# A change to a kernel

A Trainium2 kernel in raw Bass. Each change is traced through the code before it is run; then its result is given, and at the end why.

## The inputs

From the reference program:

~~~python
kernel_name = 'mk_decoder_preln_d2_seqx_r8_73dbb5'
~~~

The reference program's inputs, by name, type and shape:

~~~text
x: float32 [16, 56, 256]
ctx_2048: float32 [16, 1500, 256]
mask_BxSx4224_bf0: bool [16, 56, 528]
L0_attn_W_qkv: float32 [8192, 256]
L0_attn_W_z: float32 [4096, 256]
L0_attn_W_b: float32 [32, 256]
L0_attn_W_a: float32 [32, 256]
L0_attn_conv_w: float32 [8192, 4]
L0_attn_dt_bias: float32 [32]
L0_attn_A_log: float32 [32]
L0_attn_norm_w: float32 [128]
L0_attn_W_out: float32 [256, 4096]
L0_xattn_wq: float32 [256, 256]
L0_xattn_wk: float32 [256, 256]
L0_xattn_wv: float32 [256, 256]
L0_xattn_wo: float32 [256, 256]
L0_ffn_gate_w: float32 [8, 256]
L0_ffn_w1: float32 [8, 512, 256]
L0_ffn_w2: float32 [8, 256, 512]
L0_ffn_w3: float32 [8, 512, 256]
L1_attn_Wq: float32 [256, 256]
L1_attn_bq: float32 [256]
L1_attn_Wk: float32 [128, 256]
L1_attn_bk: float32 [128]
L1_attn_Wv: float32 [128, 256]
L1_attn_bv: float32 [128]
L1_attn_Wo: float32 [256, 256]
L1_attn_bo: float32 [256]
L1_attn_rand_matrix: float32 [8, 16]
L1_xattn_Wq: float32 [256, 2048]
L1_xattn_Wk: float32 [256, 512]
L1_xattn_Wv: float32 [256, 512]
L1_xattn_Wo: float32 [2048, 256]
L1_xattn_q_norm_w: float32 [128]
L1_xattn_k_norm_w: float32 [128]
L1_ffn_W_r: float32 [8, 256]
L1_ffn_b_r: float32 [8]
L1_ffn_W1: float32 [1024, 256]
L1_ffn_b1: float32 [1024]
L1_ffn_W2: float32 [256, 1024]
L1_ffn_b2: float32 [256]
L1_ffn_A1: float32 [8, 8, 256]
L1_ffn_B1: float32 [8, 1024, 8]
L1_ffn_A2: float32 [8, 8, 1024]
L1_ffn_B2: float32 [8, 256, 8]
~~~

## The kernel

This version passes the check below. Parts that the changes do not touch are left out, as marked.

~~~python
from collections import namedtuple
from contextlib import ExitStack
import numpy as np
import concourse.bass as bass
from concourse import mybir
F32 = mybir.dt.float32
F32R = mybir.dt.float32r
ALU = mybir.AluOpType
ACT = mybir.ActivationFunctionType
AX = mybir.AxisListType
BATCH, SEQ, HID = 16, 56, 256
PAIRS = BATCH // 2
PT = 2 * SEQ
TOK = BATCH * SEQ
HALF = TOK // 2
HPAIRS = PAIRS // 2
CC = HID // 128
BANK = 512
SPLIT_TERMS = ((0, 0), (0, 1), (1, 0))
NK, DK, NV, KC = 16, 128, 32, 4
VPK = NV // NK
GROUPS = 4
GK = NK // GROUPS
GV = GK * VPK
SYS = PAIRS * GV
UNITS = PAIRS * GV // 4
BLK = SEQ // 2
CTX, KT = 1500, 125
NKT = CTX // KT
KS = 500
# ... lines 31 to 37 stand in the diff
AF = AD // 2
QKH = AH + AHKV
XH, XKV, XD = 16, 4, 128
XG = XH // XKV
GDN_BATCHES = 3
class Shared:
    pass
def sb(nc, ctx, name, shape, dt=F32):
    return ctx.enter_context(nc.sbuf_tensor(f"{name}_sb", list(shape), dt))
def pb(nc, ctx, name, banks):
    return ctx.enter_context(nc.psum_tensor(name, [128, banks, BANK], F32))
# ... lines 49 to 52 left out
def sems(nc, ctx, tag, names, pairs="", slots=""):
    ctx.callback(nc.all_engine_barrier)
    found = [sem(nc, ctx, f"{tag}_{n}") for n in names.split()]
    found += [[sem(nc, ctx, f"{tag}_{n}{j}") for j in range(2)] for n in pairs.split()]
    found += [[sem(nc, ctx, f"{tag}_{n}{j}") for j in range(ContextValues.SLOTS)] for n in slots.split()]
    return namedtuple("Semaphores", f"{names} {pairs} {slots}")(*found)
def load_constants(nc, k, t):
    with ExitStack() as ctx:
        s = sems(nc, ctx, "init", "loaded filled")
        block = ctx.enter_context(nc.Block())
        @block.sync
        def _(sp):
            sp.dma_start(k.x[:], t["x"].rearrange("(p q) d -> q p d", q=PT)).then_inc(s.loaded, 16)
            sp.dma_start(k.ident[:], t["ident"]).then_inc(s.loaded, 16)
            sp.wait_ge(s.loaded, 32)
        @block.gpsimd
        def _(pool):
            nc.gpsimd.memset(k.ones[:], 1.0).then_inc(s.filled, 1)
            nc.gpsimd.memset(k.minus_half[:], -0.5).then_inc(s.filled, 1)
            nc.gpsimd.memset(k.half[:], 0.5).then_inc(s.filled, 1)
            nc.gpsimd.memset(k.eps6[:], 1e-6).then_inc(s.filled, 1)
            pool.wait_ge(s.filled, 4)
def store_result(nc, k, out):
    with ExitStack() as ctx:
        s = sems(nc, ctx, "end", "stored")
        block = ctx.enter_context(nc.Block())
        @block.sync
        def _(sp):
            sp.dma_start(out.rearrange("(p q) d -> q p d", q=PT), k.x[:]).then_inc(s.stored, 16)
            sp.wait_ge(s.stored, 16)
def layernorm(nc, k, tag, loads, early=(), keep=None):
    with ExitStack() as ctx:
# ... lines 85 to 88 left out
        xn = keep if keep is not None else sb(nc, ctx, f"{tag}_xn", [PT, PAIRS, HID])
        ps = pb(nc, ctx, f"{tag}_ps", 4)
        s = sems(nc, ctx, tag, "loaded stats meanvar var_ready rstd_ready xn_ready turned copied")
        block = ctx.enter_context(nc.Block())
        @block.sync
        def _(sp):
            for dst, src in loads:
                sp.dma_start(dst, src).then_inc(s.loaded, 16)
            for dst, src, landed in early:
                sp.dma_start(dst, src).then_inc(landed, 16)
            sp.wait_ge(s.loaded, 16 * len(loads))
        @block.vector
        def _(dve):
# ... lines 102 to 112 left out
            for b in (1, 3):
                dve.wait_ge(s.turned, b + 1)
                nc.vector.tensor_copy(k.xnT[:, b % CC, (b // CC) * HALF:(b // CC + 1) * HALF],
                                      ps[:, b, 0:HALF]).then_inc(s.copied, 1)
        @block.gpsimd
        def _(pool):
            pool.wait_ge(s.var_ready, 1)
            nc.gpsimd.tensor_tensor(rstd[:], vareps[:], k.minus_half[0:PT, 0:PAIRS], ALU.pow)\
                .then_inc(s.rstd_ready, 1)
        @block.tensor
        def _(pe):
            for b in range(4):
                pe.wait_ge(s.xn_ready, HPAIRS * (b // CC + 1))
                for p in range(HPAIRS):
                    last = nc.tensor.transpose(ps[:, b, p * PT:(p + 1) * PT],
                                               xn[:, (b // CC) * HPAIRS + p, (b % CC) * 128:(b % CC + 1) * 128],
                                               k.ident[0:PT, 0:PT])
                last.then_inc(s.turned, 1)
        @block.scalar
        def _(act):
            for b in (0, 2):
                act.wait_ge(s.turned, b + 1)
                nc.scalar.copy(k.xnT[:, b % CC, (b // CC) * HALF:(b // CC + 1) * HALF],
                               ps[:, b, 0:HALF]).then_inc(s.copied, 1)
def overlap_view(tensor, base, count, width):
    first = tensor[:, base, 0:width]
    return bass.AP(tensor=first.tensor, offset=first.offset, ap=[list(first.ap[0]), [1, count], [1, width]])
def gdn_gates(nc, k, t):
    with ExitStack() as ctx:
        wba = sb(nc, ctx, "gg_wba", [128, CC, 2 * NV])
        rows = sb(nc, ctx, "gg_rows", [PT, 2 * NV])
# ... lines 144 to 154 left out
        ps = pb(nc, ctx, "gg_ps", 1)
        s = sems(nc, ctx, "gg", "product expb onep a_ready absa expa lna rate dt_ready done")
        block = ctx.enter_context(nc.Block())
        psv = ps[0:PT, 0, :].rearrange("q (p n) -> q p n", p=PAIRS)
        @block.tensor
        def _(pe):
            for p in range(PAIRS):
                for c in range(CC):
                    last = nc.tensor.matmul(psv[:, p, :], k.xnT[:, c, p * PT:(p + 1) * PT], wba[:, c, :],
                                            start=(c == 0), stop=(c == CC - 1))
            last.then_inc(s.product, 1)
        @block.scalar
        def _(act):
            act.wait_ge(s.product, 1)
            nc.scalar.activation(exp_b[:], psv[:, :, 0:NV], ACT.Exp, scale=-1.0).then_inc(s.expb, 1)
            nc.scalar.activation(rate[:], rows[:, NV:2 * NV], ACT.Exp).then_inc(s.rate, 1)
            act.wait_ge(s.absa, 1)
            nc.scalar.activation(exp_a[:], absa[:], ACT.Exp, scale=-1.0).then_inc(s.expa, 1)
            act.wait_ge(s.expa, 1)
            nc.scalar.activation(ln_a[:], exp_a[:], ACT.Ln, bias=1.0).then_inc(s.lna, 1)
# ... lines 175 to 206 left out
    block = ctx.enter_context(nc.Block())
# ... lines 208 to 214 left out
    def _(sp):
        for h in range(GK):
            if h >= 2:
                sp.wait_ge(s.conv_done, 4 * (grp * GK + h - 1))
            sp.dma_start(w[:, h % 2, :], t["gdn_w"][grp * GK + h]).then_inc(s.w_in[h % 2], 16)
# ... lines 220 to 352 left out
class ContextValues:
    SLOTS = 3
    def __init__(self, nc, k, t, s, ctx, tag, ps, batch, tiles_before):
        self.nc, self.k, self.t, self.s, self.ps = nc, k, t, s, ps
        self.batch, self.before = batch, tiles_before
# ... lines 358 to 362 left out
    def load(self, act, y):
        if y >= self.SLOTS:
            act.wait_ge(self.s.v_ps, self.before + 2 * (y - self.SLOTS + 1))
        src = self.t["c_ctxT"][self.batch + y // (NKT // 2)]
        lo = y % (NKT // 2) * 2 * KT
        act.dma_start(self.raw[:, y % self.SLOTS], src[:, :, lo:lo + 256]).then_inc(self.s.v_raw[y % self.SLOTS], 16)
# ... lines 369 to 392 left out
def gdn_systems_and_solve(nc, k, t, grp, s, ctx):
# ... lines 394 to 399 left out
    ps = pb(nc, ctx, "gv_ps", 4)
    ps_v = pb(nc, ctx, "gv_psv", 2)
    made = ContextValues(nc, k, t, s, ctx, "gv", ps_v, grp * GDN_BATCHES, grp * (GDN_BATCHES * NKT))
    block = ctx.enter_context(nc.Block())
    flat = lambda x: x.rearrange("m b r c -> m b (r c)")
# ... lines 405 to 412 left out
    def _(sp):
# ... lines 414 to 416 left out
        for part in range(4):
# ... lines 418 to 420 left out
            for half in range(2):
                for b in range(2):
                    r0 = half * SEQ + b * BLK
# ... lines 424 to 437 left out
        for half in range(2):
            for b in range(2):
                r0 = half * SEQ + b * BLK
# ... lines 441 to 549 left out
    ps = pb(nc, ctx, "go_ps", 8)
    Y, R, W, O, T, OUT = (0, 1), (2, 3), 4, 5, 6, 7
    block = ctx.enter_context(nc.Block())
# ... lines 553 to 559 left out
    def _(sp):
        sp.dma_start(wo[:], t["gdn_wo"][grp]).then_inc(s.wo_in, 16)
# ... lines 562 to 712 left out
        k.after = sb(nc, ctx, "after", [PT, PT])
# ... lines 714 to 749 left out
        ps = pb(nc, ctx, "cp_ps", 8)
        s = sems(nc, ctx, "cp", "product even odd padded")
        block = ctx.enter_context(nc.Block())
        @block.gpsimd
        def _(pool):
            nc.gpsimd.memset(k.qP[:, :, :, SEQ:], 0.0).then_inc(s.padded, 1)
            pool.wait_ge(s.padded, 1)
# ... lines 757 to 788 left out
        def _(act):
            for n in range(0, 16, 2):
                evacuate(act, n, nc.scalar.copy, nc.scalar.mul)
        @block.vector
        def _(dve):
            for n in range(1, 16, 2):
                evacuate(dve, n, nc.vector.tensor_copy, nc.vector.tensor_scalar_mul)
def context_softmax(nc, k, t):
    KEYS = CTX + SEQ
    SPAN = KEYS // 4
    NT = NKT + 1
    QT = 4
    LATER = PAIRS - 2
    with ExitStack() as ctx:
# ... lines 803 to 815 left out
        block = ctx.enter_context(nc.Block())
# ... lines 817 to 819 left out
        def _(sp):
            for p in range(2, PAIRS):
                loads = list(context_loads(k, t, p))
                sp.wait_ge(s.scored, p - 1)
                for dst, src, landed in loads[0:2]:
                    sp.dma_start(dst, src).then_inc(landed, 16)
                sp.wait_ge(s.pv, p - 1)
                for dst, src, landed in loads[2:4]:
                    sp.dma_start(dst, src).then_inc(landed, 16)
        @block.tensor
        def _(pe):
            def scores(p, spans):
# ... lines 832 to 834 left out
                for i in spans:
                    lo, hi = i * SPAN, min((i + 1) * SPAN, CTX)
# ... lines 837 to 898 left out
        def copy_probs(eng, copy, p, r, copied):
            tiles = range(r * QT, min(r * QT + QT, NT))
# ... lines 901 to 946 left out
def add_projection(nc, k, tag, w, srcT, chunks, bias=None):
    with ExitStack() as ctx:
        ps = pb(nc, ctx, f"{tag}_ps", 8)
        s = sems(nc, ctx, tag, "product biased added")
        block = ctx.enter_context(nc.Block())
        @block.tensor
        def _(pe):
            for p in range(PAIRS):
                for c in range(chunks):
                    last = nc.tensor.matmul(ps[0:PT, p, 0:HID], srcT[:, c, p * PT:(p + 1) * PT], w[:, c, :],
                                            start=(c == 0), stop=(c == chunks - 1))
                last.then_inc(s.product, 1)
        @block.vector
        def _(dve):
            if bias is not None:
                nc.vector.tensor_tensor(k.x[:], k.x[:], bias.unsqueeze(1).broadcast_to([PT, PAIRS, HID]),
                                        ALU.add).then_inc(s.biased, 1)
                dve.wait_ge(s.biased, 1)
            for p in range(PAIRS):
                dve.wait_ge(s.product, p + 1)
                nc.vector.tensor_tensor(k.x[:, p, :], k.x[:, p, :], ps[0:PT, p, 0:HID], ALU.add)\
                    .then_inc(s.added, 1)
def context_attention(nc, k, t):
    with ExitStack() as ctx:
# ... lines 971 to 976 left out
        k.ca = sems(nc, ctx, "ca", "", pairs="t_in n_in")
        context_projections(nc, k, t)
        context_softmax(nc, k, t)
def route(nc, k, tag, norm_tag, weight, bias, experts=8, loads=(), awaited=None,
          pool_work=None, act_work=None, keep=None):
    N = PAIRS * experts
    with ExitStack() as ctx:
# ... lines 984 to 993 left out
        same = sb(nc, ctx, f"{tag}_same", [PT, N, experts])
        tie = sb(nc, ctx, f"{tag}_tie", [PT, N, experts])
        before = sb(nc, ctx, f"{tag}_before", [PT, N, experts])
# ... lines 997 to 999 left out
        layernorm(nc, k, norm_tag, operands, keep=keep)
        ps = pb(nc, ctx, f"{tag}_ps", 1)
        s = sems(nc, ctx, tag, "product ex chain")
        block = ctx.enter_context(nc.Block())
# ... lines 1004 to 1007 left out
        def _(sp):
            for dst, src, loaded in loads:
                sp.dma_start(dst, src).then_inc(loaded, 16)
            if awaited is not None:
                sp.wait_ge(*awaited)
# ... lines 1013 to 1015 left out
        def _(pe):
            for p in range(PAIRS):
                for c in range(CC):
                    last = nc.tensor.matmul(ps[0:PT, 0, p * experts:(p + 1) * experts],
                                            k.xnT[:, c, p * PT:(p + 1) * PT], w[:, c, :],
                                            start=(c == 0), stop=(c == CC - 1))
            last.then_inc(s.product, 1)
        @block.scalar
        def _(act):
            if act_work is not None:
                act_work(act)
            act.wait_ge(s.chain, 3)
            nc.scalar.activation(ex[:], shifted[:], ACT.Exp).then_inc(s.ex, 1)
        @block.vector
        def _(dve):
            count = [0]
            def wait_all():
                dve.wait_ge(s.chain, count[0])
# ... lines 1034 to 1055 left out
            wait_all()
            step(nc.vector.tensor_tensor(cube(more), over_e(k.prob), over_j(k.prob), ALU.is_gt))
            step(nc.vector.tensor_tensor(cube(same), over_e(k.prob), over_j(k.prob), ALU.is_equal))
            wait_all()
            step(nc.vector.tensor_tensor(cube(tie), cube(same), earlier[:]
                                         .rearrange("q (e j) -> q e j", e=experts).unsqueeze(1)
                                         .broadcast_to([PT, PAIRS, experts, experts]), ALU.mult))
            wait_all()
# ... lines 1064 to 1073 stand in the diff
        over = sb(nc, ctx, "es_over", [128, E0, ECUTS])
        tiles = sb(nc, ctx, "es_tiles", [128, E0])
        before = sb(nc, ctx, "es_before", [128, E0, E0])
        first = sb(nc, ctx, "es_first", [128, E0])
        end = sb(nc, ctx, "es_end", [128, E0])
        place = sb(nc, ctx, "es_place", [PT, PAIRS, E0])
        chosen = sb(nc, ctx, "es_chosen", [PT, 2, PAIRS, E0])
        slotf = sb(nc, ctx, "es_slotf", [PT, 2, PAIRS])
        passed = sb(nc, ctx, "es_passed", [128, ETILES, E0])
        expert = sb(nc, ctx, "es_expert", [128, ETILES])
        rowf = sb(nc, ctx, "es_rowf", [128, ETILES])
        weighed = sb(nc, ctx, "es_weighed", [PT, 2, PAIRS, E0])
# ... lines 1086 to 1098 stand in the diff
            nc.tensor.matmul(count, plan[0:PT, 0:128], picked[:], start=True, stop=False)
            for p in range(PAIRS):
                last = nc.tensor.matmul(count[:, p + 1:, :], k.ones[0:PT, :],
# ... lines 1102 to 1107 stand in the diff
            def step(ins):
                ins.then_inc(s.planned, 1)
                done[0] += 1
            def settled():
                dve.wait_ge(s.planned, done[0])
            nc.vector.memset(picked[:, PAIRS, :], 0.0).then_inc(s.picked, 1)
            nc.vector.tensor_scalar(picked[:, 0:PAIRS, :], k.rank[:], 1.5, None, ALU.is_lt).then_inc(s.picked, 2)
            for m in range(2):
# ... lines 1116 to 1121 left out
            dve.wait_ge(s.counted, 1)
# ... lines 1123 to 1141 left out
            nc.vector.tensor_copy(k.slots[:], slotf[:]).then_inc(s.slots, 1)
# ... lines 1143 to 1148 left out
            settled()
            step(nc.vector.tensor_scalar(rowf[:], expert[:], float(E0 - 1), 128.0, ALU.min, ALU.mult))
            settled()
            nc.vector.tensor_scalar(k.rows[:], rowf[:], PART, None, ALU.add).then_inc(s.rows, 1)
            step(nc.vector.tensor_tensor(total[:], wraw[:, 0, :], wraw[:, 1, :], ALU.add))
            settled()
            step(nc.vector.reciprocal(rtotal[:], total[:]))
            settled()
# ... lines 1157 to 1262 stand in the diff
                    nc.vector.tensor_copy(flat(xT[:, i % 2]), pt[:, i % 2, 0:HID]).then_inc(s.xT, 1)
                i = n - 1
                if 0 <= i < ETILES:
                    dve.wait_ge(s.gated, i + 1)
                    dve.wait_ge(s.upped, 2 * i + 2)
                    if i >= 2:
                        dve.wait_ge(s.downed, i - 1)
                    nc.vector.tensor_tensor(flat(hid[:, i % 2]), gate[:, i % 2, :], up[:, i % 2 * 2 + 1, :],
# ... lines 1271 to 1296 stand in the diff
        k.prob = sb(nc, ctx, "rs_prob", [PT, PAIRS, E0])
        k.rank = sb(nc, ctx, "rs_rank", [PT, PAIRS, E0])
        k.wchoice = sb(nc, ctx, "rs_wchoice", [PT, 2, PAIRS])
# ... lines 1300 to 1317 stand in the diff
    PI = float(np.float32(np.pi))
    TWO_PI_HI = 6.28125
    TWO_PI_LO = 2 * np.pi - TWO_PI_HI
    with ExitStack() as ctx:
        w = sb(nc, ctx, "fp_w", [128, CC, 512])
        brow = sb(nc, ctx, "fp_brow", [PT, 512])
        cos = sb(nc, ctx, "fp_cos", [PT, AD])
# ... lines 1325 to 1341 left out
        ps = pb(nc, ctx, "fp_ps", 8)
        made = ContextValues(nc, k, t, k.fv, ctx, "fp", ps[:, 2:4], GROUPS * GDN_BATCHES, 0)
        s = sems(nc, ctx, "fp", "loaded product biased chain ssqm norm rnorm turned copied feat argued ready sined")
        block = ctx.enter_context(nc.Block())
        by_pair = lambda x, p: x[:, p * QKH:(p + 1) * QKH, :].rearrange("q h d -> q (h d)")
        @block.sync
        def _(sp):
            for dst, name in ((k.wo, "f_wo"), (k.bo, "f_bo")):
                sp.dma_start(dst[:], t[name]).then_inc(s.loaded, 16)
            made.load_weights(sp)
            sp.wait_ge(s.loaded, 32)
        @block.tensor
        def _(pe):
# ... lines 1355 to 1364 left out
            for turn in range(PAIRS + 1):
                if turn < PAIRS:
                    if turn >= 2:
                        pe.wait_ge(s.copied, turn - 1)
# ... lines 1369 to 1372 left out
                    last.then_inc(s.turned, 1)
# ... lines 1374 to 1376 left out
                pe.wait_ge(s.copied, p + 1)
# ... lines 1378 to 1384 left out
        def _(act):
# ... lines 1386 to 1391 left out
            for p in range(PAIRS):
                act.wait_ge(s.turned, p + 1)
                if p >= 2:
                    act.wait_ge(s.feat, p - 1)
                nc.scalar.copy(rotT[:, p % 2, :], ps[:, p % 2, 0:3 * PT]).then_inc(s.copied, 1)
# ... lines 1397 to 1400 left out
        def _(dve):
            count = [0]
            def step(ins):
                ins.then_inc(s.chain, 1)
                count[0] += 1
                dve.wait_ge(s.chain, count[0])
# ... lines 1407 to 1442 left out
def feature_mix(nc, k, t):
    QN, KN = AH * AD, AHKV * AD
    with ExitStack() as ctx:
# ... lines 1446 to 1450 left out
        ps = pb(nc, ctx, "fm_ps", 4)
        ps_v = pb(nc, ctx, "fm_psv", 2)
        FIRST = GROUPS * GDN_BATCHES + 1
        TILES = (BATCH - FIRST) * NKT
        made = ContextValues(nc, k, t, k.fv, ctx, "fm", ps_v, FIRST, NKT)
        s = sems(nc, ctx, "fm", "prod scored prod2 mixed out back turned copied")
        block = ctx.enter_context(nc.Block())
        @block.gpsimd
        def _(pool):
            for p in range(PAIRS):
                if p >= 2:
                    pool.wait_ge(s.scored, p - 1)
                feat = k.feat[:, p * QKH:(p + 1) * QKH, :]
                nc.gpsimd.tensor_tensor(prod[:, p % 2], feat[:, 0:AH, :].unsqueeze(2)
                                        .broadcast_to([PT, AH, AHKV, AD]),
                                        feat[:, AH:, :].unsqueeze(1).broadcast_to([PT, AH, AHKV, AD]),
                                        ALU.mult).then_inc(s.prod, 1)
# ... lines 1468 to 1480 left out
        def _(sp):
            made.load_weights(sp)
            for p in range(PAIRS):
                sp.wait_ge(s.mixed, p + 1)
                for e in range(2):
                    sp.dma_start(k.scratch_f[2 * p + e].rearrange("h t d -> t h d"),
                                 mixed[e * SEQ:(e + 1) * SEQ, p]).then_inc(s.out, 16)
            sp.wait_ge(s.out, 16 * BATCH)
            flat = k.scratch_f.rearrange("b h t d -> (b h t d)").rearrange("(p q n) -> q p n", q=PT, n=HID)
            sp.dma_start(again[:], flat).then_inc(s.back, 16)
# ... lines 1491 to 1503 left out
        def _(act):
            for y in range(made.SLOTS):
                made.load(act, y)
            for x in range(TILES):
                made.evict(act, x, TILES)
            made.finish(act, TILES)
            for b in range(4):
                act.wait_ge(s.turned, b + 1)
                nc.scalar.mul(k.oT[:, b % CC, (b // CC) * HALF:(b // CC + 1) * HALF], ps[:, b, 0:HALF],
                              2.0 / AD).then_inc(s.copied, 1)
def feature_attention(nc, k, t):
    with ExitStack() as ctx:
# ... lines 1516 to 1520 left out
        k.scratch_f = nc.dram_tensor("scratch_f", [BATCH, AH, SEQ, AD], F32, kind="Internal").ap()
# ... lines 1522 to 1532 left out
def grouped_queries(nc, k, t, pre):
    QUADS = PAIRS * XKV
    with ExitStack() as ctx:
# ... lines 1536 to 1546 left out
        ps = pb(nc, ctx, "gq_ps", 4)
        pt = pb(nc, ctx, "gq_pt", 2)
        s = sems(nc, ctx, "gq", "product squared ssq mean rms normed turned weight copied")
        out = [sem(nc, ctx, f"gq_out{j}") for j in range(2)]
        block = ctx.enter_context(nc.Block())
        quad = lambda x: x.rearrange("q (v n) -> q v n", v=4)
        @block.sync
        def _(sp):
            sp.dma_start(k.raw[:], t["x_ctxT"][0]).then_inc(pre.raw_in, 16)
            sp.dma_start(wraw[:], t["x_wk"]).then_inc(pre.w_in, 16)
            sp.wait_ge(pre.split, 2)
            sp.dma_start(k.raw[:], t["x_ctxT"][1]).then_inc(pre.raw_in, 16)
            for p in range(PAIRS):
                sp.wait_ge(s.copied, XKV * (p + 1))
                sp.dma_start(k.scratch_q[p], qT[:, p % 2]).then_inc(out[p % 2], 16)
            for j in range(2):
                sp.wait_ge(out[j], 16 * (PAIRS // 2))
# ... lines 1564 to 1584 left out
        def _(act):
            act.wait_ge(s.weight, 1)
            for u in range(QUADS + 2):
# ... lines 1588 to 1596 left out
                if v >= 0:
                    p, g = v // XKV, v % XKV
                    act.wait_ge(s.turned, v + 1)
                    if p >= 2:
                        act.wait_ge(out[p % 2], 16 * (p // 2))
                    nc.scalar.mul(qT[:, p % 2, :, g * 4:(g + 1) * 4, :].rearrange("d j h n -> d h j n"),
                                  pt[:, v % 2, 0:4 * PT].rearrange("d (h j n) -> d h j n", h=4, j=2), nws[:]).then_inc(s.copied, 1)
# ... lines 1604 to 1615 left out
        def _(dve):
            nc.vector.scalar_tensor_tensor(out=nws[:], in0=nw[:, 0:1], scalar=float(XD) ** -0.5, in1=nw[:, 1:2],
                                           op0=ALU.mult, op1=ALU.mult).then_inc(s.weight, 1)
            for u in range(QUADS):
# ... lines 1620 to 1632 left out
                if u >= 2:
                    dve.wait_ge(s.turned, u - 1)
# ... lines 1635 to 1637 left out
def grouped_softmax(nc, k, t, pre):
    HP = XH // 2
    TILES = [2, 2, 2, 2, 2, 2, 0, 0]
    FIRST = [sum(TILES[:h]) for h in range(HP + 1)]
    QT = 4
    PV = 2 * QT
    PIECES = NKT // QT
    ROUNDS = NKT // QT
    with ExitStack() as ctx:
# ... lines 1647 to 1668 left out
        s = sems(nc, ctx, "gx", "scored negmax exped rtotal probn pv stored projected added "
                 "k_ps k_sq k_ssq k_mean k_rms k_normed wo_in q_in q_high q_split k_high k_low", pairs="val_in")
        turned = [sem(nc, ctx, f"gx_turned{j}") for j in range(2)]
        copied = [sem(nc, ctx, f"gx_copied{j}") for j in range(2)]
        block = ctx.enter_context(nc.Block())
# ... lines 1674 to 1676 left out
        def plan(first, last):
            tasks, n = [], 0
            def turn(kind, e, x):
                nonlocal n
                tasks.append((kind, e, x, n % 2, n // 2))
                n += 1
# ... lines 1683 to 1686 left out
            for e in range(2 * HP):
                j, h = e // HP % 2, e % HP
                making = not (last and j == 1)
                made = list(range(FIRST[h - 1], FIRST[h])) if making and h else []
                tiles = list(range(FIRST[h], FIRST[h + 1])) if making else []
# ... lines 1692 to 1700 left out
                for tile in made:
                    if tile % QT == QT - 1 and not (last and tile // QT > 0):
                        tasks.append(("split", e, tile // QT, None, None))
                if e % 2 and (e > 1 or not first):
                    tasks.append(("late_values", e - 3, 0, 0, copies))
                if old:
                    turn("turn_probs", e - 1, ROUNDS - 1)
                tasks.append(("norm", e, 0, None, None))
                if h % 2 and not (last and j == 1 and h == HP - 1):
                    tasks.append(("low_keys", e, (h // 2 + 1) % XKV, None, None))
                if h == 0 and not (last and j == 1):
# ... lines 1712 to 1722 stand in the diff
                    tasks.append(("high_keys", e, (h // 2 + 1) % XKV, None, so_far()))
                if e == 1 and not first:
                    tasks.append(("project", -1, 0, None, None))
            return tasks
        def ending():
            tasks = [("turn_probs", -1, r, r % 2, r // 2) for r in range(ROUNDS)]
            uses = ((ROUNDS + 1) // 2, ROUNDS // 2)
            return tasks + [("early_values", -2, 0, (ROUNDS - 1) % 2, uses),
                            ("late_values", -2, 0, (ROUNDS - 1) % 2, uses), ("project", -1, 0, None, None)]
        def pairs(eng, task):
# ... lines 1733 to 1754 left out
        def _(sp):
            def load(n):
                sp.wait_ge(pre.split, 2 * n)
                sp.dma_start(k.raw[:], t["x_ctxT"][n]).then_inc(pre.raw_in, 16)
# ... lines 1759 to 1791 left out
        def _(pe):
            def make_keys(slot, count, tile, pieces, fresh=False):
                if tile % QT == 0:
                    pe.wait_ge(pre.split, 2 * pieces)
                if not fresh:
                    pe.wait_ge(s.k_normed, count - 1)
                lo = tile % QT * KT
# ... lines 1799 to 1803 left out
            def turn_keys(tile, count, bank, use):
                pe.wait_ge(s.k_normed, count + 1)
                pe.wait_ge(copied[bank], use)
# ... lines 1807 to 1809 left out
                last.then_inc(turned[bank], 1)
            def task(i, kind, e, n, bank, use):
# ... lines 1812 to 1825 left out
                elif kind == "turn_keys":
                    slot, count = key_tile(i, e, n)
                    turn_keys(n, count, bank, use)
                elif kind == "make_keys":
                    slot, count = key_tile(i, e, n)
                    pn = PIECES * (j + 1) + n // QT
                    make_keys(pn % 2, count, n, 2 * PIECES * i + pn + 1)
                elif kind == "turn_probs":
                    if n == 0:
                        pe.wait_ge(s.probn, step + 1)
                    pe.wait_ge(copied[bank], use)
# ... lines 1837 to 2009 left out
def lora_slots(nc, k, a1):
    ER = E1 * R1
    with ExitStack() as ctx:
        chosen = sb(nc, ctx, "ls_chosen", [PT, 2, PAIRS, E1])
        z = sb(nc, ctx, "ls_z", [PT, 2, PAIRS, 128])
        ps = pb(nc, ctx, "ls_ps", 1)
        pt = pb(nc, ctx, "ls_pt", 4)
        s = sems(nc, ctx, "ls", "product onehot chosen weight scaled zeroed masked turned copied low summed")
        block = ctx.enter_context(nc.Block())
        psv = ps[0:PT, 0, :].rearrange("q (p n) -> q p n", p=PAIRS)
        @block.gpsimd
        def _(pool):
            nc.gpsimd.memset(z[:], 0.0).then_inc(s.zeroed, 1)
# ... lines 2023 to 2037 left out
        def _(act):
            for n in range(4):
                act.wait_ge(s.turned, n + 1)
                nc.scalar.copy(k.zs[:, 0, n // 2, (n % 2) * HALF:(n % 2 + 1) * HALF], pt[:, n, 0:HALF])\
                    .then_inc(s.copied, 1)
# ... lines 2043 to 2069 left out
def lora_mlp(nc, k, w1s, b1xs, b1, w2a2, b2x, b2):
    FT = F1 // 128
    ER = E1 * R1
    with ExitStack() as ctx:
# ... lines 2074 to 2077 left out
        up = pb(nc, ctx, "lm_up", 4)
        down = pb(nc, ctx, "lm_down", 2)
        pt = pb(nc, ctx, "lm_pt", 2)
        s = sems(nc, ctx, "lm", "upped differed based changed first_gelued gelued downed weighed parted zeroed summed turned copied last added")
        block = ctx.enter_context(nc.Block())
# ... lines 2083 to 2086 left out
        def _(pool):
            nc.gpsimd.memset(z2[:], 0.0).then_inc(s.zeroed, 1)
# ... lines 2089 to 2147 left out
        def _(dve):
# ... lines 2149 to 2163 left out
            for n in range(2 * PAIRS):
                p, m = n // 2, n % 2
                dve.wait_ge(s.downed, n + 1)
# ... lines 2167 to 2180 left out
            for p in range(PAIRS):
                dve.wait_ge(s.last, p + 1)
                nc.vector.tensor_tensor(k.x[:, p, :], k.x[:, p, :], up[0:PT, p % 4, 0:HID], ALU.add)\
                    .then_inc(s.added, 1)
def routed_lora(nc, k, t):
    with ExitStack() as ctx:
# ... lines 2187 to 2195 left out
        ER, FT = E1 * R1, F1 // 128
# ... lines 2197 to 2205 left out
        s = sems(nc, ctx, "rl", "loaded high low")
# ... lines 2207 to 2209 left out
        def high_parts(act):
            for parts, src in to_split:
                if src is w1:
                    act.wait_ge(s.loaded, 16 * len(operands))
                nc.scalar.copy(parts[:, 0], src[:]).then_inc(s.high, 1)
# ... lines 2215 to 2219 left out
        route(nc, k, "r1", "ln5", t["r1_w"], t["r1_b"], loads=[(dst[:], t[name], s.loaded) for dst, name in operands],
              awaited=(s.loaded, 16 * len(operands)), pool_work=low_parts,
              act_work=high_parts)
# ... lines 2223 to 2229 left out
        k.ident = sb(nc, ctx, "ident", [128, 128])
# ... lines 2231 to 2241 left out
def lay_out(**inputs):
# ... lines 2243 to 2246 left out
    def rows(v, n):
# ... lines 2248 to 2253 left out
    for h in range(NK):
        r0 = [qd + h * DK, h * DK, 2 * qd + 2 * h * DK, 2 * qd + (2 * h + 1) * DK]
# ... lines 2256 to 2265 left out
    same = (r // SEQ) == (c // SEQ)
# ... lines 2267 to 2274 left out
    nat[:, 0:KT] = a["ctx_2048"].reshape(BATCH, NKT, KT, HID).transpose(0, 2, 1, 3)
    o["c_ctx"] = nat
    for n in "qkvo":
        o[f"c_w{n}"] = chunked(a[f"L0_xattn_w{n}"])
    o["r0_w"] = chunked(a["L0_ffn_gate_w"])
    e = np.arange(E0)
    o["earlier"] = rows((e[None, :] < e[:, None]).astype(np.float32).reshape(-1), PT)
    w1, w2, w3 = a["L0_ffn_w1"], a["L0_ffn_w2"], a["L0_ffn_w3"]
# ... lines 2283 to 2291 stand in the diff
    o["f_b"] = rows(np.concatenate([a["L1_attn_bq"], a["L1_attn_bk"], a["L1_attn_bv"]]), PT)
    o["f_wo"] = chunked(a["L1_attn_Wo"])
    o["f_bo"] = rows(a["L1_attn_bo"], PT)
    inv = (1.0 / np.float32(10000.0) ** (np.arange(0, AD, 2, dtype=np.float32) / AD)).astype(np.float32)
    ang = np.arange(SEQ, dtype=np.float32)[:, None] * inv[None, :]
    ang = np.concatenate([ang, ang], axis=1)
    sign = np.where(np.arange(AD) < AF, -1.0, 1.0).astype(np.float32)
# ... lines 2299 to 2332 left out
~~~

## The check

Each version is built for the chip and then run in the instruction-level simulator with its race detector on. The run must end, and the outputs must be finite and agree with the reference within bounds. A version can fail by a data race, a semaphore race, a deadlock, NaN or inf, wrong values, a read of memory that it has not written, or a refusal by the build. The simulator fills memory that was never written with NaN and refuses most reads of bytes that still belong to an earlier tile.

## Change 1, to the kernel above

~~~diff
--- before.py
+++ after.py
@@ -31,7 +31,7 @@
 NKS = CTX // KS
 E0, F0 = 8, 512
 ECUTS = TOK // 128
-ETILES, WSLOTS = 2 * ECUTS + E0 - 1, 4
+ETILES, WSLOTS, EROW = 2 * ECUTS + E0 - 1, 4, HID + 1
 E1, R1, F1 = 8, 8, 1024
 LSCALE = 2.0
 AH, AHKV, AD = 16, 8, 16
@@ -1064,10 +1064,12 @@
             step(nc.vector.tensor_tensor(before[:], more[:], tie[:], ALU.add))
             wait_all()
             step(nc.vector.tensor_reduce(k.rank[:].rearrange("q p e -> q (p e)"), before[:], AX.X, ALU.add))
-def expert_slots(nc, k, t, s, plan):
+def routed_experts(nc, k, t, s, plan):
     CUTS, AT = plan[:, 128:128 + ECUTS], plan[:, 128 + ECUTS:128 + ECUTS + ETILES]
     EARLIER = plan[:, 128 + ECUTS + ETILES:128 + ECUTS + ETILES + E0 * E0]
-    PART = plan[:, 128 + ECUTS + ETILES + E0 * E0:]
+    PART = plan[:, 128 + ECUTS + ETILES + E0 * E0:128 + ECUTS + ETILES + E0 * E0 + 1]
+    FT = F0 // 128
+    W13 = CC * F0
     with ExitStack() as ctx:
         picked = sb(nc, ctx, "es_picked", [PT, PAIRS + 1, E0])
         onehot = sb(nc, ctx, "es_onehot", [PT, 2, PAIRS, E0])
@@ -1086,13 +1088,43 @@
         wraw = sb(nc, ctx, "es_wraw", [PT, 2, PAIRS])
         total = sb(nc, ctx, "es_total", [PT, PAIRS])
         rtotal = sb(nc, ctx, "es_rtotal", [PT, PAIRS])
-        ps = pb(nc, ctx, "es_ps", 1)
-        count = ps[:, 0, 0:(PAIRS + 1) * E0].rearrange("q (p e) -> q p e", e=E0)
+        xr = sb(nc, ctx, "et_xr", [128, ETILES, EROW])
+        xT = sb(nc, ctx, "et_xT", [128, 2, CC, 128])
+        gate = sb(nc, ctx, "et_gate", [128, 2, FT * 128])
+        hid = sb(nc, ctx, "et_hid", [128, 2, FT, 128])
+        home = sb(nc, ctx, "et_home", [128, ETILES], mybir.dt.uint32)
+        res = sb(nc, ctx, "et_res", [128, 3, HID])
+        got = sb(nc, ctx, "et_got", [PT, 2, PAIRS, HID])
+        up = pb(nc, ctx, "et_up", 4)
+        pt = pb(nc, ctx, "et_pt", 2)
+        down = pb(nc, ctx, "et_down", 2)
+        count = pt[:, 0, 0:(PAIRS + 1) * E0].rearrange("q (p e) -> q p e", e=E0)
         w_in = (s.w_in0, s.w_in1, s.w_in2, s.w_in3)
+        x_in = (s.x_in0, s.x_in1, s.x_in2, s.x_in3)
+        got_in = (s.got0, s.got1, s.got2, s.got3)
+        res_out = (s.res_out0, s.res_out1, s.res_out2)
         block = ctx.enter_context(nc.Block())
+        w13 = [[k.we[:, j, m * W13:(m + 1) * W13].rearrange("c (k n) -> c k n", k=CC) for m in range(2)]
+               for j in range(WSLOTS)]
+        w2 = [k.we[:, j, 2 * W13:].rearrange("c (k n) -> c k n", k=FT) for j in range(WSLOTS)]
+        flat = lambda x: x.rearrange("q f n -> q (f n)")
+        GROUPS_X = (0, 3, 9, 15, ETILES)
+        def group_of(i):
+            return sum(i >= g for g in GROUPS_X[1:])
         @block.sync
         def _(sp):
-            sp.wait_ge(s.cleared, 16)
+            sp.wait_ge(s.scattered, 32 * PAIRS)
+            for g in range(4):
+                lo, hi = GROUPS_X[g], GROUPS_X[g + 1]
+                sp.dma_start(xr[:, lo:hi, :], k.slot_rows[lo * 128:hi * 128].rearrange("(i q) d -> q i d", q=128))\
+                    .then_inc(x_in[g], 16)
+            for j in range(3):
+                sp.wait_ge(res_out[j], 16 * (ETILES // 3))
+            rows = k.result_rows[0:2 * TOK].rearrange("(m p q) d -> m p q d", m=2, q=PT)
+            for g in range(4):
+                for m in range(2):
+                    sp.dma_start(got[:, m, 2 * g:2 * g + 2, :], rows[m, 2 * g:2 * g + 2].rearrange("p q d -> q p d"))\
+                        .then_inc(got_in[g], 16)
         @block.tensor
         def _(pe):
             pe.wait_ge(s.picked, 3)
@@ -1102,6 +1134,53 @@
                                         picked[:, p, :].unsqueeze(1).broadcast_to([PT, PAIRS - p, E0]),
                                         start=False, stop=(p == PAIRS - 1))
             last.then_inc(s.counted, 1)
+            for n in range(ETILES + 2):
+                i = n
+                if i < ETILES:
+                    pe.wait_ge(x_in[group_of(i)], 16)
+                    if i >= 2:
+                        pe.wait_ge(s.xT, i - 1)
+                    for c in range(CC):
+                        last = nc.tensor.transpose(pt[:, i % 2, c * 128:(c + 1) * 128],
+                                                   xr[:, i, c * 128:(c + 1) * 128], k.ident[:])
+                    last.then_inc(s.turned, 1)
+                i = n - 1
+                if 0 <= i < ETILES:
+                    pe.wait_ge(s.xT, i + 1)
+                    pe.wait_ge(w_in[i % WSLOTS], 16 * (i // WSLOTS) + 16)
+                    if i >= 2:
+                        pe.wait_ge(s.hidden, i - 1)
+                    for m in range(2):
+                        for f in range(FT):
+                            for c in range(CC):
+                                last = nc.tensor.matmul(up[:, i % 2 * 2 + m, f * 128:(f + 1) * 128],
+                                                        w13[i % WSLOTS][m][:, c, f * 128:(f + 1) * 128],
+                                                        xT[:, i % 2, c, :], start=(c == 0), stop=(c == CC - 1))
+                        last.then_inc(s.upped, 1)
+                i = n - 2
+                if 0 <= i < ETILES:
+                    pe.wait_ge(s.hidden, i + 1)
+                    if i >= 2:
+                        pe.wait_ge(s.evicted, i - 1)
+                    for f in range(FT):
+                        last = nc.tensor.matmul(down[:, i % 2, 0:HID], hid[:, i % 2, f, :], w2[i % WSLOTS][:, f, :],
+                                                start=(f == 0), stop=(f == FT - 1))
+                    last.then_inc(s.downed, 1)
+        @block.scalar
+        def _(act):
+            for n in range(ETILES + 1):
+                i = n
+                if i < ETILES:
+                    act.wait_ge(s.upped, 2 * i + 1)
+                    if i >= 2:
+                        act.wait_ge(s.hidden, i - 1)
+                    nc.scalar.activation(gate[:, i % 2, :], up[:, i % 2 * 2, :], ACT.Silu).then_inc(s.gated, 1)
+                i = n - 1
+                if 0 <= i < ETILES:
+                    act.wait_ge(s.downed, i + 1)
+                    if i >= 3:
+                        act.wait_ge(res_out[i % 3], 16 * (i // 3))
+                    nc.scalar.copy(res[:, i % 3, :], down[:, i % 2, 0:HID]).then_inc(s.evicted, 1)
         @block.vector
         def _(dve):
             done = [0]
@@ -1157,106 +1236,11 @@
             step(nc.vector.tensor_tensor(k.wchoice[:], wraw[:], rtotal[:].unsqueeze(1)
                                          .broadcast_to([PT, 2, PAIRS]), ALU.mult))
             settled()
-        @block.gpsimd
-        def _(pool):
-            pool.wait_ge(s.cleared, 16)
-            pool.wait_ge(s.slots, 1)
-            for m in range(2):
-                for p in range(PAIRS):
-                    nc.gpsimd.indirect_dma_start(k.slot_rows, bass.IndirectOffsetOnAxis(k.slots[:, m, p:p + 1], 0),
-                                                 k.xn[:, p, :], None).then_inc(s.scattered, 16)
-            pool.wait_ge(s.rows, 1)
-            for i in range(WSLOTS):
-                nc.gpsimd.indirect_dma_start(k.we[:, i, :], None, t["s_w"],
-                                             bass.IndirectOffsetOnAxis(k.rows[:, i:i + 1], 0)).then_inc(w_in[i], 16)
-            pool.wait_ge(s.scattered, 32 * PAIRS)
-def expert_tiles(nc, k, t, s):
-    FT = F0 // 128
-    W13 = CC * F0
-    with ExitStack() as ctx:
-        xr = sb(nc, ctx, "et_xr", [128, 3, HID])
-        xT = sb(nc, ctx, "et_xT", [128, 2, CC, 128])
-        gate = sb(nc, ctx, "et_gate", [128, 2, FT * 128])
-        hid = sb(nc, ctx, "et_hid", [128, 2, FT, 128])
-        res = sb(nc, ctx, "et_res", [128, 2, HID])
-        got = sb(nc, ctx, "et_got", [PT, PAIRS, 2, HID])
-        up = pb(nc, ctx, "et_up", 4)
-        pt = pb(nc, ctx, "et_pt", 2)
-        down = pb(nc, ctx, "et_down", 2)
-        w_in, x_in = (s.w_in0, s.w_in1, s.w_in2, s.w_in3), (s.x_in0, s.x_in1, s.x_in2)
-        got_in = (s.got0, s.got1, s.got2, s.got3, s.got4, s.got5, s.got6, s.got7)
-        block = ctx.enter_context(nc.Block())
-        w13 = [[k.we[:, j, m * W13:(m + 1) * W13].rearrange("c (k n) -> c k n", k=CC) for m in range(2)]
-               for j in range(WSLOTS)]
-        w2 = [k.we[:, j, 2 * W13:].rearrange("c (k n) -> c k n", k=FT) for j in range(WSLOTS)]
-        flat = lambda x: x.rearrange("q f n -> q (f n)")
-        @block.sync
-        def _(sp):
-            def load(i):
-                if i >= 3:
-                    sp.wait_ge(s.turned, i - 2)
-                sp.dma_start(xr[:, i % 3, :], k.slot_rows[i * 128:(i + 1) * 128]).then_inc(x_in[i % 3], 16)
-            for i in range(3):
-                load(i)
-            for i in range(ETILES):
-                if i + 3 < ETILES:
-                    load(i + 3)
-                sp.wait_ge(s.evicted, i + 1)
-                sp.dma_start(k.result_rows[i * 128:(i + 1) * 128], res[:, i % 2, :]).then_inc(s.res_out[i % 2], 16)
-        @block.tensor
-        def _(pe):
-            for n in range(ETILES + 2):
-                i = n
-                if i < ETILES:
-                    pe.wait_ge(x_in[i % 3], 16 * (i // 3) + 16)
-                    if i >= 2:
-                        pe.wait_ge(s.xT, i - 1)
-                    for c in range(CC):
-                        last = nc.tensor.transpose(pt[:, i % 2, c * 128:(c + 1) * 128],
-                                                   xr[:, i % 3, c * 128:(c + 1) * 128], k.ident[:])
-                    last.then_inc(s.turned, 1)
-                i = n - 1
-                if 0 <= i < ETILES:
-                    pe.wait_ge(s.xT, i + 1)
-                    pe.wait_ge(w_in[i % WSLOTS], 16 * (i // WSLOTS) + 16)
-                    if i >= 2:
-                        pe.wait_ge(s.hidden, i - 1)
-                    for m in range(2):
-                        for f in range(FT):
-                            for c in range(CC):
-                                last = nc.tensor.matmul(up[:, i % 2 * 2 + m, f * 128:(f + 1) * 128],
-                                                        w13[i % WSLOTS][m][:, c, f * 128:(f + 1) * 128],
-                                                        xT[:, i % 2, c, :], start=(c == 0), stop=(c == CC - 1))
-                        last.then_inc(s.upped, 1)
-                i = n - 2
-                if 0 <= i < ETILES:
-                    pe.wait_ge(s.hidden, i + 1)
-                    if i >= 2:
-                        pe.wait_ge(s.evicted, i - 1)
-                    for f in range(FT):
-                        last = nc.tensor.matmul(down[:, i % 2, 0:HID], hid[:, i % 2, f, :], w2[i % WSLOTS][:, f, :],
-                                                start=(f == 0), stop=(f == FT - 1))
-                    last.then_inc(s.downed, 1)
-        @block.scalar
-        def _(act):
             for n in range(ETILES + 1):
                 i = n
                 if i < ETILES:
-                    act.wait_ge(s.upped, 2 * i + 1)
-                    if i >= 2:
-                        act.wait_ge(s.hidden, i - 1)
-                    nc.scalar.activation(gate[:, i % 2, :], up[:, i % 2 * 2, :], ACT.Silu).then_inc(s.gated, 1)
-                i = n - 1
-                if 0 <= i < ETILES:
-                    act.wait_ge(s.downed, i + 1)
-                    if i >= 2:
-                        act.wait_ge(s.res_out[i % 2], 16 * (i // 2))
-                    nc.scalar.copy(res[:, i % 2, :], down[:, i % 2, 0:HID]).then_inc(s.evicted, 1)
-        @block.vector
-        def _(dve):
-            for n in range(ETILES + 1):
-                i = n
-                if i < ETILES:
+                    dve.wait_ge(x_in[group_of(i)], 16)
+                    nc.vector.tensor_copy(home[:, i:i + 1], xr[:, i, HID:HID + 1]).then_inc(s.home, 1)
                     dve.wait_ge(s.turned, i + 1)
                     if i >= 2:
                         dve.wait_ge(s.upped, 2 * (i - 1))
@@ -1271,26 +1255,39 @@
                                             ALU.mult).then_inc(s.hidden, 1)
             for p in range(PAIRS):
                 for m in range(2):
-                    dve.wait_ge(got_in[p], 32)
+                    dve.wait_ge(got_in[p // 2], 32)
                     if m:
                         dve.wait_ge(s.added, 2 * p + 1)
-                    nc.vector.scalar_tensor_tensor(out=k.x[:, p, :], in0=got[:, p, m, :],
+                    nc.vector.scalar_tensor_tensor(out=k.x[:, p, :], in0=got[:, m, p, :],
                                                    scalar=k.wchoice[:, m, p:p + 1], in1=k.x[:, p, :],
                                                    op0=ALU.mult, op1=ALU.add).then_inc(s.added, 1)
         @block.gpsimd
         def _(pool):
-            for i in range(WSLOTS, ETILES):
-                pool.wait_ge(s.downed, i - WSLOTS + 1)
+            def weights(i):
                 nc.gpsimd.indirect_dma_start(k.we[:, i % WSLOTS, :], None, t["s_w"],
                                              bass.IndirectOffsetOnAxis(k.rows[:, i:i + 1], 0))\
                     .then_inc(w_in[i % WSLOTS], 16)
-            for j in range(2):
-                pool.wait_ge(s.res_out[j], 16 * ((ETILES + 1 - j) // 2))
-            for p in range(PAIRS):
-                for m in range(2):
-                    nc.gpsimd.indirect_dma_start(got[:, p, m, :], None, k.result_rows,
-                                                 bass.IndirectOffsetOnAxis(k.slots[:, m, p:p + 1], 0))\
-                        .then_inc(got_in[p], 16)
+            pool.wait_ge(s.cleared, 16)
+            pool.wait_ge(s.slots, 1)
+            for n in range(2 * PAIRS):
+                m, p = n // PAIRS, n % PAIRS
+                nc.gpsimd.indirect_dma_start(k.slot_rows, bass.IndirectOffsetOnAxis(k.slots[:, m, p:p + 1], 0),
+                                             k.xn[:, m, p, :], None).then_inc(s.scattered, 16)
+                if n == 6:
+                    pool.wait_ge(s.rows, 1)
+                    weights(0)
+                if n == 10:
+                    weights(1)
+            for i in range(2, WSLOTS):
+                weights(i)
+            for i in range(ETILES):
+                if i + WSLOTS < ETILES:
+                    pool.wait_ge(s.downed, i + 1)
+                    weights(i + WSLOTS)
+                pool.wait_ge(s.evicted, i + 1)
+                pool.wait_ge(s.home, i + 1)
+                nc.gpsimd.indirect_dma_start(k.result_rows, bass.IndirectOffsetOnAxis(home[:, i:i + 1], 0),
+                                             res[:, i % 3, :], None).then_inc(res_out[i % 3], 16)
 def routed_swiglu(nc, k, t):
     with ExitStack() as ctx:
         k.t = t
@@ -1300,18 +1297,23 @@
         k.slots = sb(nc, ctx, "rs_slots", [PT, 2, PAIRS], mybir.dt.uint32)
         k.rows = sb(nc, ctx, "rs_rows", [128, ETILES], mybir.dt.uint32)
         plan = sb(nc, ctx, "rs_plan", [128, t["s_plan"].shape[1]])
-        k.xn = sb(nc, ctx, "rs_xn", [PT, PAIRS, HID])
+        k.xn = sb(nc, ctx, "rs_xn", [PT, 2, PAIRS, EROW])
         k.we = sb(nc, ctx, "rs_we", [128, WSLOTS, 2 * CC * F0 + F0 // 128 * HID])
-        k.slot_rows = nc.dram_tensor("slot_rows", [ETILES * 128, HID], F32, kind="Internal").ap()
-        k.result_rows = nc.dram_tensor("result_rows", [ETILES * 128, HID], F32, kind="Internal").ap()
-        s = sems(nc, ctx, "rs", "cleared plan_in picked counted planned slots rows scattered turned xT upped gated hidden "
-                 "downed evicted added w_in0 w_in1 w_in2 w_in3 x_in0 x_in1 x_in2 "
-                 "got0 got1 got2 got3 got4 got5 got6 got7", pairs="res_out")
-        route(nc, k, "r0", "ln2", t["r0_w"], None, keep=k.xn,
+        k.slot_rows = nc.dram_tensor("slot_rows", [ETILES * 128, EROW], F32, kind="Internal").ap()
+        k.result_rows = nc.dram_tensor("result_rows", [2 * TOK + 128, HID], F32, kind="Internal").ap()
+        s = sems(nc, ctx, "rs", "cleared plan_in copied picked counted planned slots rows scattered home turned xT upped gated "
+                 "hidden downed evicted added w_in0 w_in1 w_in2 w_in3 x_in0 x_in1 x_in2 x_in3 got0 got1 got2 got3 "
+                 "res_out0 res_out1 res_out2")
+        ids = plan[0:PT, t["s_plan"].shape[1] - 2 * PAIRS:].rearrange("q (m p) -> q m p", m=2)
+        def second_copy(act):
+            nc.scalar.copy(k.xn[:, 1, :, 0:HID], k.xn[:, 0, :, 0:HID]).then_inc(s.copied, 1)
+            act.wait_ge(s.plan_in, 16)
+            nc.scalar.copy(k.xn[:, :, :, HID], ids).then_inc(s.copied, 1)
+            act.wait_ge(s.copied, 2)
+        route(nc, k, "r0", "ln2", t["r0_w"], None, keep=k.xn[:, 0, :, 0:HID], act_work=second_copy,
               loads=[(plan[:], t["s_plan"], s.plan_in), (k.slot_rows, t["s_empty"], s.cleared)],
               awaited=(s.plan_in, 16))
-        expert_slots(nc, k, t, s, plan)
-        expert_tiles(nc, k, t, s)
+        routed_experts(nc, k, t, s, plan)
 def feature_products(nc, k, t):
     NH = PAIRS * QKH
     MAGIC = 1.5 * 2.0 ** 23
@@ -1712,11 +1714,12 @@
                     tasks.append(("halve_queries", e, 0, None, None))
                 if e % 2 == 0 and old:
                     tasks.append(("early_values", e - 2, 0, (n - 1) % 2, so_far()))
-                for tile in made:
-                    turn("turn_keys", e, tile)
-                for tile in tiles:
-                    tasks.append(("make_keys", e, tile, None, None))
-                    tasks.append(("square_keys", e, tile, None, None))
+                for x in range(max(len(made), len(tiles))):
+                    if x < len(tiles):
+                        tasks.append(("make_keys", e, tiles[x], None, None))
+                        tasks.append(("square_keys", e, tiles[x], None, None))
+                    if x < len(made):
+                        turn("turn_keys", e, made[x])
                 for tile in tiles:
                     tasks.append(("sum_keys", e, tile, None, None))
                 if h % 2 == 0 and not (last and j == 1 and h == HP - 2):
@@ -2283,9 +2286,12 @@
     row = np.concatenate([128.0 * np.arange(ECUTS), np.arange(ETILES) + 0.5, (e[None, :] < e[:, None]).reshape(-1)])
     after = np.zeros((128, 128))
     after[0:PT, 0:PT] = np.arange(PT)[:, None] < np.arange(PT)[None, :]
-    o["s_plan"] = f(np.concatenate([after, np.broadcast_to(row, (128, row.size)), np.arange(128)[:, None]],
+    o["s_plan"] = f(np.concatenate([after, np.broadcast_to(row, (128, row.size)), np.arange(128)[:, None],
+                                    np.arange(2 * PAIRS)[None, :] * PT + np.arange(128)[:, None]],
                                    axis=1).astype(np.float32))
-    o["s_empty"] = np.zeros((ETILES * 128, HID), np.float32)
+    empty = np.zeros((ETILES * 128, EROW), np.float32)
+    empty[:, HID] = 2 * TOK + np.arange(ETILES * 128) % 128
+    o["s_empty"] = empty
     o["s_w"] = f(np.concatenate([np.concatenate([chunked(w1[i]).reshape(128, -1), chunked(w3[i]).reshape(128, -1),
                                            chunked(w2[i]).reshape(128, -1)], axis=1) for i in range(E0)]))
     o["f_w"] = chunked(np.concatenate([a["L1_attn_Wq"], a["L1_attn_Wk"], a["L1_attn_Wv"]]))
~~~

### Trace

1. Hunks in the diff's order.
 - Constant `EROW = HID + 1` = 257.
 - `expert_slots` and `expert_tiles` merge into `routed_experts`; `PART` is bounded to one column.
 - Buffers: `xr` holds 21 tiles, `res` 3 slots, `home` is uint32, `got` is reordered. `es_ps` goes and `count` moves into `pt` bank 0.
 - Sync: four grouped loads on `x_in`, then plain loads of `got`.
 - PE and ACT loops move in; `res_out` has three semaphores.
 - DVE: `home` copy added, and `got_in[p // 2]`.
 - Pool: weight gathers are interleaved with the row scatter; results are scattered by `home`.
 - `routed_swiglu`: `k.xn` gains a second copy and an id column; DRAM shapes and semaphores change.
 - `plan` in `grouped_softmax`: `make_keys`, `square_keys` and `turn_keys` interleave.
 - Host: `s_plan` gains 16 id columns; `s_empty` gains a home column.

2. Shapes. TOK = 896, ECUTS = 7, ETILES = 21. `s_plan` has 128+7+21+64+1+16 = 237 columns. `PART` is column 220 and `ids` is 221:237, viewed as [112, 2, 8]. `k.xn[:, :, :, HID]` is also [112, 2, 8]. Ids run to 15*112+111 = 1791, exact in fp32. Padding homes are 1792 + r%128, up to 1919, inside the 1920 rows of `result_rows`. PSUM is 4+2+2 = 8 banks.

3. Space. The larger buffers are `k.we` 49152 B, `xr` 21588, `k.xn` 16448, `got` 16384, `res` 3072, `xT` 2048, `gate` and `hid` 8192. That is about 117 KB plus a few KB of planning tiles. The outer residents are not all printed, so no exact total can be formed.

4. Who writes `k.xn` before its first read? Layernorm fills `k.xn[:, 0, :, 0:HID]`; its closing `ctx.callback(nc.all_engine_barrier)` precedes route's block. `second_copy` copies half 0 to half 1, waits `plan_in` 16, writes column HID, then waits `copied` 2. Sync in the same block loads `plan`, so that wait is fed. Route's own barrier comes before Pool's scatter, so all 257 columns are in place.

5. Is the clear still ordered before the scatter? The sync wait on `cleared` went, but Pool keeps `pool.wait_ge(s.cleared, 16)` before the first scatter. Sync loads `xr` only after `scattered` reaches 32*8 = 256, the sum of sixteen DMAs of 16. Every row of `xr` is therefore a scattered row or a row of `s_empty`, never unwritten.

6. `count` in `pt` bank 0: can the transpose of tile 0 overwrite it under a DVE read? PE waits `x_in[0]`, which follows `scattered`, which follows `s.slots`. DVE increments `slots` after deriving the slots from `count`. Lines 1123 to 1148 are partly left out; the printed lines after them read `expert`, `rowf` and `wraw`, not `count`. The chain closes the visible reads.

7. Groups: `GROUPS_X` is (0, 3, 9, 15, 21). Tile 0 gives group 0, tile 3 group 1, tile 14 group 2, tile 20 group 3. Each `x_in` has exactly one DMA, so waiting for 16 is exact. DVE makes the same wait before its `home` read. The uint32 copy has the form already used for `k.slots`.

8. Weights. Slots 0 to 3 are gathered first; `weights(0)` follows `rows`. At i = 0 Pool waits `downed` 1, then refills slot 0 with tile 4. PE waits `w_in[0]` at 16, then 32. At i = 16 the refill is tile 20 in slot 0, total 96 = 16*(20//4)+16. No slot has two outstanding loads, since `downed` implies PE met the earlier one.

9. Result slots. ACT writes tile 3 into slot 0 after `res_out[0]` ≥ 16; tile 20 uses slot 2 and waits 16*6 = 96. DMA i+3 is issued after `evicted` i+4, which follows that wait, so increments on one semaphore stay ordered. Each semaphore ends at 7*16 = 112, equal to sync's wait of 16*(21//3). Both loads per `got_in[g]` give 32, the value DVE waits for.

10. Cyclic waits? PE at trip n does transpose n, up n-1, down n-2. ACT does gate n before evicting n-1. Eviction of 0 follows gate 1, which needs up 1 at PE trip 2; down 2 at trip 4 needs `evicted` 1. Up 4 needs `weights(4)`, which needs only `downed` 1; scatter 0 needs `evicted` 1 and `home` 1. At the tail, ACT n = 21 evicts tile 20 and Pool scatters it. No cycle appears.

11. Do two result scatters touch the same DRAM rows? Real ids are unique over (m, p, q), so rows 0 to 1791 are each written once. Padding is unique within one tile, since r%128 is the row in the tile. Across tiles it repeats: if tiles 19 and 20 are both empty, both write rows 1792 to 1919. Pool issues 20 after `evicted` 21 without waiting on `res_out` of 19. The Trainium skill's DMA page says same-queue DMAs are not ordered in their writes, so this is a genuine unordered overlap on hardware. Those rows are never read: sync loads only `k.result_rows[0:2 * TOK]`, and the values there are finite zeros from zero input rows. No result can change. Whether the detector resolves runtime indices, or orders indirect DMAs issued on one Pool queue, is not shown. The earlier sixteen unordered scatters into one `slot_rows` tensor show only that whole-tensor overlap of such scatters is not refused. This suspicion remains open.

12. `grouped_softmax`. The list becomes make, square, turn, make, square, turn. The sequence of turns, with `n % 2` and `n // 2`, is unchanged. `make_keys` waits `k_normed` ≥ count-1; for two new tiles that asks for the previous two normalised, which the turns asked for too. Consumers walk the same list. A make moved ahead of a turn overwrites a `ps_k` slot only after that tile's normalisation, while the turn takes the normalised copy. At h = 6 `made` is [10, 11] and `tiles` is empty; the max of the lengths covers both. Some consumer lines are left out.

13. Weighing: data flow, counts and banks close. The riskiest access is the padding overlap of step 11; no wait orders it, though sync's slice keeps the rows out of every result. The forecast is a pass, with a data race on those rows as the main alternative.

Verdict before the run: it passes the check (chance of passing: 62 in 100).

### Result

The version failed with a data race.

~~~text
RaceCondition: Single-core race (core 0)
WRITE(result_rows) without proper synchronization with prior op WRITE(result_rows) that updates rs_res_out1 to 16, but this WRITE only waited on rs_res_out1 >= 0 since its last clear or decrement (64 increments before that are not counted). Both are SDMA packets (numbered per (queue, engine) ring, over the whole run, in the order their producers registered them): prior is packet #23 on SWDGE queue 0 (qPoolDynamic) engine 10; current is packet #27 on SWDGE queue 0 (qPoolDynamic) engine 10: same ring (engine 10), but no packet from #23 up to (not including) #27 carries DMB or WB, and a bit on th [cut]
Prior Instruction I-7041 :  PL DMACopy out=[dt.float32@result_rows_set:[[256, 1920], [1, 256]]] in=[dt.float32@et_res_sb_set+256:[[768, 128], [1, 256]], dt.uint32@et_home_sb_set+1:[[21, 128], [1, 1]], R[Pool_last_index_7039]] queue=qPoolDynamic mode=Copy oob_is_err=True cce_op=AluOpType.bypass single_packet=False ant_dge_precooked=False  update:S[rs_res_out1]+=16
Current Instruction I-7059 :  PL DMACopy out=[dt.float32@result_rows_set:[[256, 1920], [1, 256]]] in=[dt.float32@et_res_sb_set:[[768, 128], [1, 256]], dt.uint32@et_home_sb_set+3:[[21, 128], [1, 1]], R[Pool_last_index_7057]] queue=qPoolDynamic mode=Copy oob_is_err=True cce_op=AluOpType.bypass single_packet=False ant_dge_precooked=False  update:S[rs_res_out0]+=16
~~~

## Trying a fix

Step 11 found it: scatters through `home` columns 1 and 3 both write `result_rows`, the later without counting `rs_res_out1`. `np.arange(ETILES * 128) % 128` repeats padding homes across tiles, likely at both tiles' tails. Each slot row needs its own home, without serialising Pool.

~~~diff
--- before.py
+++ after.py
@@ -1301,5 +1301,5 @@
         k.we = sb(nc, ctx, "rs_we", [128, WSLOTS, 2 * CC * F0 + F0 // 128 * HID])
         k.slot_rows = nc.dram_tensor("slot_rows", [ETILES * 128, EROW], F32, kind="Internal").ap()
-        k.result_rows = nc.dram_tensor("result_rows", [2 * TOK + 128, HID], F32, kind="Internal").ap()
+        k.result_rows = nc.dram_tensor("result_rows", [2 * TOK + ETILES * 128, HID], F32, kind="Internal").ap()
         s = sems(nc, ctx, "rs", "cleared plan_in copied picked counted planned slots rows scattered home turned xT upped gated "
                  "hidden downed evicted added w_in0 w_in1 w_in2 w_in3 x_in0 x_in1 x_in2 x_in3 got0 got1 got2 got3 "
@@ -2291,5 +2291,5 @@
                                    axis=1).astype(np.float32))
     empty = np.zeros((ETILES * 128, EROW), np.float32)
-    empty[:, HID] = 2 * TOK + np.arange(ETILES * 128) % 128
+    empty[:, HID] = 2 * TOK + np.arange(ETILES * 128)
     o["s_empty"] = empty
     o["s_w"] = f(np.concatenate([np.concatenate([chunked(w1[i]).reshape(128, -1), chunked(w3[i]).reshape(128, -1),
~~~

Padding homes become 1792 to 4479, one per slot row, exact in fp32 and inside the enlarged 4480-row DRAM tensor. Real ids stay below 1792, so no two result scatters share a row. SBUF and semaphore counts stay unchanged. The message pairs tiles 1 and 3 rather than 0 and 1, which suggests that the detector resolves indices. Later loads of `got` or the changed key order could still hide a fault. Chance of passing: 88 in 100.

The patched version passed the check.

The run confirms that no detected race or other fault remains once every slot row has its own home; a chip was not run. The patch removes the shared rows and adds no wait, so result scatters may still overlap in time. It gives up memory only: `result_rows` grows from 1920 to 4480 rows. Neither hunk was run alone.

## Why change 1 failed

The deciding rule is that of the Trainium skill's DMA page, and of the message: on one ring, a later packet's write is not ordered after an earlier packet's write. Before result scatter 3, Pool waits for `downed`, `evicted` and `home` at 4, none of which shows that scatter 1 has landed.

Before the change each tile was stored to its own rows, `k.result_rows[i * 128:(i + 1) * 128]`, so these writes needed no order between them.

By the code a chip's result is not harmed: padding rows start as zeros, and sync reads only `k.result_rows[0:2 * TOK]`. A chip was not run.

On a chip. Only the checker objects to this; by the code and the pages no harm to the result on a chip follows (not run).

The trace in hindsight. Step 11 found the overlap and the missing wait, then left the matter open: "Whether the detector resolves runtime indices, or orders indirect DMAs issued on one Pool queue, is not shown." Step 13 still forecast a pass, noting that "sync's slice keeps the rows out of every result". That settles the values; the check also fails on a race between two writes that nobody reads.

The step had already cited the skill page that denies same-queue write order, so ordering by the queue had no support.

Its example, "if tiles 19 and 20 are both empty", is one case of the overlap. Two partly filled tiles also collide at every row offset where both are padded, and 1792 slots over 8 experts average 224, which makes such tiles likely.

The trace named no second fault, and the run of the patched version showed none.

To carry over. When plain per-tile stores become an indirect scatter, list the destination of every row, padding included. Two scatters in flight that share a row need a semaphore wait or an explicit Pool drain between them to pass the race check, even if the row is never read; giving each row its own destination removes the need.
